# A change to a kernel

A Trainium2 kernel in Tile. Each change is traced through the code before it is run; then its result is given, and at the end why.

## The inputs

From the reference program:

~~~python
kernel_name = 'mk_seq_postln_d1_jaxref_r8_3449e5'
~~~

The reference program's inputs, by name, type and shape:

~~~text
L0_attn_x: float32 [2, 1024, 256]
L0_attn_Wq: float32 [256, 256]
L0_attn_Wk: float32 [256, 64]
L0_attn_Wv: float32 [256, 64]
L0_attn_Wo: float32 [256, 256]
L0_ffn_router_w: float32 [8, 256]
L0_ffn_gate_up_proj: float32 [8, 256, 1024]
L0_ffn_down_proj: float32 [8, 512, 256]
L0_ffn_shared_gate_w: float32 [256, 512]
L0_ffn_shared_up_w: float32 [256, 512]
L0_ffn_shared_down_w: float32 [512, 256]
~~~

## The kernel

This version passes the check below. Parts that the changes do not touch are left out, as marked.

~~~python
from contextlib import ExitStack
import concourse.bass as bass
import concourse.tile as tile
from concourse import mybir
from concourse.bass import ts
from concourse.masks import make_identity
from concourse._compat import with_exitstack
F32 = mybir.dt.float32
I32 = mybir.dt.int32
AF = mybir.ActivationFunctionType
ALU = mybir.AluOpType
AX = mybir.AxisListType
PSUM = bass.MemoryType.PSUM
P = 128
N_HEAD = 16
N_KV = 4
REP = N_HEAD // N_KV
HD = 16
PAD = 32
ROW_POS = 0
ROW_MAX = 1
ROW_HEAD = 16
EPS = 1e-5
MASKED = -3.0e38
LEAD = 10
MANUAL = {
# ... lines 27 to 32 left out
def alibi_slopes():
    start = 2.0 ** (-(2.0 ** (-(4 - 3))))
    return [start * start**i for i in range(N_KV)]
# ... lines 36 to 51 left out
):
    nc = tc.nc
    B, T, C = x.shape
    E, _, F2 = gate_up.shape
    FF = F2 // 2
    KC = C // P
    FC = FF // P
    QT = T // P
    NTT = B * QT
    TB = 512
    TPB = TB // P
    HALF = N_KV // 2
    OWN = 2
    NO = NTT - OWN
    QU = 4
    QP = P // QU
    SLOTS = (E * OWN + NO) * P
    ROW = C + 4
    NUM, WT = C, C + 1
    GROUPS = [(0, QT), (QT + TPB, TPB), (QT, TPB)]
# ... lines 72 to 74 left out
    const = ctx.enter_context(tc.tile_pool(name="const", bufs=1))
    stat = ctx.enter_context(tc.tile_pool(name="stat", bufs=4))
    attn_scope = ExitStack()
    acon = attn_scope.enter_context(tc.tile_pool(name="acon", bufs=1))
    xs = const.tile([P, NTT, ROW], F32, tag="xs", name="xs")
    wq_raw = acon.tile([P, KC, C], F32, tag="wq_raw", name="wq_raw")
    wk_raw = acon.tile([P, KC, N_KV * HD], F32, tag="wk_raw", name="wk_raw")
    wv_sb = acon.tile([P, KC, N_KV * HD], F32, tag="wv", name="wv_sb")
    wo_sb = acon.tile([P, KC, C], F32, tag="wo", name="wo_sb")
    rw_raw = acon.tile([E, C], F32, tag="rw_raw", name="rw_raw")
# ... lines 85 to 92 left out
    sh_gu = const.tile([P, KC, F2], F32, tag="sh_gu", name="sh_gu")
    sh_d = const.tile([P, FC, C], F32, tag="sh_d", name="sh_d")
    mnegs = []
    for i in range(2):
        m = acon.tile([P, REP, N_KV, PAD], F32, tag=f"mneg{i}", name=f"mneg{i}")
        nc.gpsimd.memset(m, 0.0)
        mnegs.append(m)
    ident = const.tile([P, P], F32, tag="ident", name="ident")
    make_identity(nc, ident)
    neg_half = const.tile([P, 1], F32, tag="neg_half", name="neg_half")
    nc.gpsimd.memset(neg_half, -0.5)
    wq_r = acon.tile([P, KC, REP, N_KV, HD], F32, tag="wq_r", name="wq_r")
    wk_pad = acon.tile([P, KC, N_KV, PAD], F32, tag="wk_pad", name="wk_pad")
# ... lines 106 to 116 left out
    rowsel = acon.tile([P, 2], F32, tag="rowsel", name="rowsel")
    qbias = acon.tile([P, 1], F32, tag="qbias", name="qbias")
    slopes = acon.tile([P, N_KV], F32, tag="slopes", name="slopes")
# ... lines 120 to 126 left out
    kaug = acon.tile([P, T], F32, tag="kaug", name="kaug")
# ... lines 128 to 131 left out
    causal = acon.tile([P, P], F32, tag="causal", name="causal")
# ... lines 133 to 143 left out
    for b in range(B):
        v = acon.tile([P, QT, N_KV, PAD], F32, tag=f"v{b}", name=f"v_{b}")
# ... lines 146 to 148 left out
    iota_e = const.tile([P, E], F32, tag="iota_e", name="iota_e")
# ... lines 150 to 152 left out
    ones = const.tile([P, P], F32, tag="ones", name="ones")
    nc.gpsimd.memset(ones, 1.0)
    before = const.tile([P, P], F32, tag="before", name="before")
# ... lines 156 to 164 left out
    hot = const.tile([P, NTT, E], F32, tag="hot", name="hot")
    top = const.tile([P, NTT], F32, tag="top", name="top")
    first_e = const.tile([P, NTT], F32, tag="first_e", name="first_e")
    rank_f = const.tile([P, NTT], F32, tag="rank_f", name="rank_f")
    slots = const.tile([P, NTT], I32, tag="slots", name="slots")
    slots2 = const.tile([P, NTT], I32, tag="slots2", name="slots2")
    cum = const.tile([P, NTT + 1, E], F32, tag="cum", name="cum")
    nc.gpsimd.memset(cum[:, 0], 0.0)
    more_e = const.tile([P, NO * QU], I32, tag="more_e", name="more_e")
    how_many = const.tile([P, 1], I32, tag="how_many", name="how_many")
    x1T = const.tile([P, KC, NTT * P], F32, tag="x1T", name="x1T")
    rwT = acon.tile([P, KC, E], F32, tag="rwT", name="rwT")
    logits = const.tile([P, NTT, E], F32, tag="logits", name="logits")
    slot_x = tc.dram_tile([SLOTS, ROW], F32, name="slot_x")
    z_dram = tc.dram_tile([NTT * P, C], F32, name="z_dram")
    slot_xt = slot_x.rearrange("(n p) c -> p n c", p=P)
# ... lines 181 to 184 left out
    def layernorm(t):
        st = stat.tile([P, nc.vector.BN_STATS_DIM], F32, tag="bn", name="bn")
        mv = stat.tile([P, nc.vector.BN_AGGR_DIM], F32, tag="mv", name="mv")
        rstd = stat.tile([P, 1], F32, tag="rstd", name="rstd")
        nc.vector.bn_stats(st, t)
        nc.vector.bn_aggr(mv, st)
        nc.vector.tensor_scalar_add(rstd, mv[:, 1:2], EPS)
        nc.gpsimd.tensor_tensor(rstd, rstd, neg_half, ALU.pow)
        return lambda: nc.vector.tensor_scalar(
            t, t, mv[:, 0:1], rstd, ALU.subtract, ALU.mult
        )
    def scatter(to, rows, index, last, group):
        inst = nc.gpsimd.indirect_dma_start(
            out=to,
            out_offset=bass.IndirectOffsetOnAxis(ap=index, axis=0),
            in_=rows,
            in_offset=None,
            bounds_check=last,
            oob_is_err=False,
        )
        tc.declare_no_dep(inst.ins, group=group, reason="rows differ")
        tc.add_to_no_dep_group(group, inst.ins)
    def scatter_x(tt, index):
        scatter(slot_x, xs[:, tt, :], index, SLOTS - 1, "x")
    with (
        tc.tile_pool(name="xT", bufs=1) as xTp,
        tc.tile_pool(name="qk", bufs=2) as qkp,
        tc.tile_pool(name="probT", bufs=4) as ptp,
        tc.tile_pool(name="rowmax", bufs=2) as mp,
        tc.tile_pool(name="y", bufs=2) as yp,
        tc.tile_pool(name="rt", bufs=1) as rtp,
        tc.tile_pool(name="sh", bufs=1) as shp,
        tc.tile_pool(name="ps_st", bufs=6, space=PSUM) as ps_st,
        tc.tile_pool(name="ps_y", bufs=1, space=PSUM) as ps_y,
        tc.tile_pool(name="ps_m", bufs=1, space=PSUM) as ps_m,
        tc.manual_schedule(engines=MANUAL),
    ):
        qT, kT, xT = {}, {}, {}
        def pj_tile(name):
            return ps_m.tile([P, 512], F32, tag="m", name=name)
        def own_tiles(b, xTb):
            xT[b] = xTb
            kT[b] = qkp.tile([P, T], F32, tag="kT", name=f"kT_{b}")
            qT[b] = qkp.tile([P, REP, T], F32, tag="qT", name=f"qT_{b}")
        def other_rows(b, i, copy):
            copy(qT[b][:, :, i : i + 512], qbias.unsqueeze(2).broadcast_to([P, REP, 512]))
        def project(dst, b, w, cols):
            for c in range(KC):
                nc.tensor.matmul(
                    dst, lhsT=w(c), rhs=xT[b][:, c, cols], start=(c == 0), stop=(c == KC - 1)
                )
        def wq_of(m):
            return lambda c: wq_r[:, c, 2 * m : 2 * m + 2].rearrange("p r g d -> p (r g d)")
        def wk_of(c):
            return wk_pad[:, c].rearrange("p g d -> p (g d)")
        def bank(name):
            return ps_st.tile([P, 512], F32, tag="st", name=name)
        def turn_x(b, i):
            if b not in xT:
                xTb = ptp.tile([P, KC, T], F32, tag="pT", name=f"xT_{b}")
                own_tiles(b, xTb)
                for j in range(0, T, 512):
                    other_rows(b, j, nc.gpsimd.tensor_copy)
            for c in range(KC):
                tp = bank("xtp")
                for j in range(4):
                    nc.tensor.transpose(tp[:, ts(j, P)], xs[:, b * QT + i + j, ts(c, P)], ident)
                nc.scalar.copy(xT[b][:, c, i * P : (i + 4) * P], tp)
        def do_kv(b, i):
# ... lines 254 to 258 left out
            for j in range(4):
                for c in range(KC):
                    nc.tensor.matmul(
                        pv[:, j].rearrange("p g d -> p (g d)"),
                        lhsT=xT[b][:, c, ts(i + j, P)],
                        rhs=wv_sb[:, c, :],
                        start=(c == 0),
# ... lines 266 to 268 left out
        def do_q(b, i):
            cols = slice(i * P, (i + 4) * P)
            stage = ptp.tile([P, N_KV, 512], F32, tag="pT", name="q_all")[:, :2]
            for m in range(2):
                pj = bank("qpj")
                project(pj, b, wq_of(m), cols)
                if (b, i) == (0, 0) and m == 1:
                    nc.vector.tensor_copy(stage[:, m], pj)
                else:
                    nc.scalar.copy(stage[:, m], pj)
            to = qT[b].rearrange("p (m r) t -> p r m t", r=2)
            for r in range(2):
                for g in range(N_KV):
                    row = (r * N_KV + g) * HD
                    nc.sync.dma_start(
                        out=to[g * PAD + ROW_HEAD : g * PAD + ROW_HEAD + HD, r, :, cols],
                        in_=stage[row : row + HD],
                    )
        halves = [(b, i) for b in range(B) for i in range(0, QT, 4)][1:]
        def projections():
            pieces = []
            for h, after in zip(halves, [*halves[1:], None]):
                if h != halves[0]:
                    pieces.append((14, lambda h=h: do_kv(*h)))
                if after:
                    pieces.append((4, lambda h=after: turn_x(*h)))
                pieces.append((14, lambda h=h: do_q(*h)))
            return pieces
        def first_projections():
            own_tiles(0, xTp.tile([P, KC, T], F32, tag="xT", name="xT_0"))
# ... lines 299 to 303 left out
            for c in range(KC):
                tp = bank("xtp0")
                for j in range(4):
                    nc.tensor.transpose(tp[:, ts(j, P)], xs[:, j, ts(c, P)], ident)
                nc.scalar.copy(xT[0][:, c, cols], tp)
            other_rows(0, 0, nc.scalar.copy)
            other_rows(0, 512, nc.gpsimd.tensor_copy)
# ... lines 311 to 314 left out
        def s_units(b, qt):
            units, done = [], 0
            while done <= qt:
                n = 4 if qt + 1 - done >= 4 else 2 if qt + 1 - done >= 2 else 1
                units = [(r, 4 // n, done, n) for r in range(0, REP, 4 // n)] + units
                done += n
            return [(b, qt, *u) for u in units]
        rowmax, parts = {}, {}
        def start_s(unit, h, j):
            b, qt, r0, nr, key, n = unit
            if (b, qt) not in rowmax:
                rowmax[b, qt] = (
                    mp.tile([P, N_KV, REP, P], F32, tag="diag", name="diag"),
                    mp.tile([P, N_KV, REP, 4], F32, tag="past", name="past", bufs=6),
                )
                parts[b, qt] = {qt: 0}
            if key != qt:
                parts[b, qt].setdefault(key, len(parts[b, qt]))
            g = h * HALF + j
            rows = slice(g * PAD, (g + 1) * PAD)
            sp = bank("s_ps")
            return sp, [
                lambda r=r: nc.tensor.matmul(
                    sp[:, r * n * P : (r + 1) * n * P],
                    lhsT=qT[b][rows, r0 + r, ts(qt, P)],
                    rhs=kT[b][rows, key * P : (key + n) * P],
                    start=True,
                    stop=True,
# ... lines 343 to 345 left out
        def end_s(unit, h, sp, last):
# ... lines 347 to 363 left out
            for j in range(HALF):
                to, block = diag[:, h * HALF + j, heads], sp[j][:, :, past_n * P :]
                if j == 0:
                    bound = causal.unsqueeze(1).broadcast_to([P, nr, P])
                    nc.vector.tensor_tensor(to, block, bound, ALU.min)
                else:
                    nc.scalar.copy(to, block)
            if r0 + nr < REP or not last:
# ... lines 372 to 381 left out
            for g in range(N_KV):
                at(
                    slot + (1 + g // 2 if slot < 0 or (b and qt < 2) else 2 + g),
                    lambda g=g: nc.vector.tensor_reduce(
                        past[:, g, :, 0], diag[:, g], AX.X, ALU.max, negate=True
# ... lines 387 to 389 left out
        def join_maxima(b, qt):
            past = rowmax.pop((b, qt))[1]
            nc.vector.tensor_reduce(
                mnegs[qt % 2][:, :, :, ROW_MAX].rearrange("p r g -> p g r"),
                past[:, :, :, : len(parts[b, qt])],
                AX.X,
                ALU.min,
            )
        def spread_maxima(b, qt):
            mT = ps_m.tile([P, REP, P], F32, tag="m", name="mT")
            for r in range(REP):
                nc.tensor.transpose(
                    mT[:, r, :], mnegs[qt % 2][:, r].rearrange("p g d -> p (g d)"), ident
                )
            q = mp.tile([P, REP, P], F32, tag="qS", name="qS")
            nc.vector.tensor_add(q, qT[b][:, :, ts(qt, P)], mT)
            qS[b, qt] = q
        probs, yTs = {}, {}
        def start_t(b, qt, kt, h, j):
            g = h * HALF + j
            rows = slice(g * PAD, (g + 1) * PAD)
            tp = bank("t_ps")
            return tp, [
                lambda: nc.tensor.matmul(
                    tp,
                    lhsT=kT[b][rows, ts(kt, P)],
                    rhs=qS[b, qt][rows].rearrange("p r q -> p (r q)"),
                    start=True,
                    stop=True,
                )
            ]
        def end_t(b, qt, kt, h, tp):
            if (b, qt, kt) not in probs:
                if kt == qt:
                    p = ptp.tile([P, N_KV, 512], F32, tag="pD", name="pD", bufs=2)
                else:
                    p = ptp.tile([P, N_KV, 512], F32, tag="pT", name="pT")
# ... lines 427 to 443 left out
            at(
                slot + (3 + h if qt >= 3 else 1),
                lambda: nc.scalar.activation(p, p, AF.Exp),
            )
        def product(b, qt, kt, start, stop):
            p = probs.pop((b, qt, kt))
            if start:
                yTs[b, qt] = ps_y.tile([P, 512], F32, tag="y", name="yT")
# ... lines 452 to 459 left out
            if stop:
                posts.append([slot + 1, finish(b, qt)])
                posts[-1].append(next(posts[-1][1]))
        def small_tile(shape, name):
            if bursts_left:
                return ps_m.tile(shape, F32, tag="m", name=name)
            return ps_st.tile(shape, F32, tag="st", name=name)
        def finish(b, qt):
            tt = b * QT + qt
            y_raw = yp.tile([P, REP, P], F32, tag="y_raw", name="y_raw")
            y_n = yp.tile([P, N_KV, REP, HD], F32, tag="y_n", name="y_n")
            y_nT = yp.tile([P, KC, P], F32, tag="y_nT", name="y_nT")
            nc.scalar.copy(y_raw.rearrange("p r q -> p (r q)"), yTs.pop((b, qt)))
            yield 2, 1
            yq = small_tile([P, REP, N_KV, PAD], "yq")
            for r in range(REP):
                nc.tensor.transpose(yq[:, r].rearrange("p g d -> p (g d)"), y_raw[:, r, :], ident)
            rs = stat.tile([P, REP, N_KV], F32, tag="rs", name="rs")
# ... lines 478 to 482 left out
            )
            yield 1, 2 if s_queue else 1
            tp = small_tile([P, KC, P], "ytp")
            for c in range(KC):
                nc.tensor.transpose(
                    tp[:, c, :], y_n.rearrange("p g r d -> p (g r d)")[:, ts(c, P)], ident
                )
            nc.scalar.copy(y_nT, tp)
# ... lines 491 to 498 left out
            def end_norm():
                if norm:
                    norm.pop()()
            if s_queue:
                at(slot + 2, end_norm)
                yield 1, 4
            else:
                end_norm()
                yield 1, 1 + slot % 2
            end_norm()
            tp = small_tile([P, KC, P], "x1tp")
            for c in range(KC):
                nc.tensor.transpose(tp[:, c, :], xs[:, tt, ts(c, P)], ident)
            nc.scalar.copy(x1T[:, :, ts(tt, P)], tp)
            yield 2, 1
            lg = small_tile([P, E], "lg")
            for c in range(KC):
                nc.tensor.matmul(
                    lg,
                    lhsT=x1T[:, c, ts(tt, P)],
                    rhs=rwT[:, c, :],
                    start=(c == 0),
# ... lines 521 to 524 left out
        def route(k, spread):
# ... lines 526 to 554 left out
            nc.tensor.matmul(
                rank2, lhsT=before, rhs=hot_.rearrange("p t e -> p (t e)"), start=True, stop=False
            )
            nc.tensor.matmul(
# ... lines 559 to 564 left out
            place_f = rtp.tile([P, QT, E], F32, tag="place_f", name="place_f")[:, :n]
            slot_f = rtp.tile([P, QT], F32, tag="slot_f", name="slot_f")[:, :n]
            past_f = rtp.tile([P, QT], F32, tag="past_f", name="past_f")[:, :n]
# ... lines 568 to 571 left out
            nc.vector.tensor_scalar(
                past_f, rank_, float(OWN * P), float(SLOTS), ALU.is_ge, ALU.mult
            )
            nc.vector.tensor_scalar(first_, first_, float(E), float(OWN * P), ALU.add, ALU.mult)
            nc.vector.tensor_add(slot_f, rank_, first_)
            nc.vector.tensor_add(slot_f, slot_f, past_f)
# ... lines 578 to 582 left out
        def shared_pieces(tb):
            h = []
            def gate_and_up(f):
                if not h:
                    h.append(mp.tile([P, FC, TB], F32, tag="diag", name="h_sh"))
                gu = [bank("gu_sh") for k in range(2)]
                for k in range(2):
                    for c in range(KC):
                        col = k * FF + f * P
                        nc.tensor.matmul(
                            gu[k],
                            lhsT=sh_gu[:, c, col : col + P],
                            rhs=x1T[:, c, ts(tb, TB)],
                            start=(c == 0),
                            stop=(c == KC - 1),
                        )
                th = shp.tile([P, TB], F32, tag="th", name="th")
                nc.scalar.activation(th, gu[0], AF.Tanh, scale=0.5)
                nc.vector.scalar_tensor_tensor(
                    h[0][:, f], th, 1.0, gu[0], ALU.add, ALU.mult
                )
                nc.vector.scalar_tensor_tensor(
                    h[0][:, f], h[0][:, f], 0.5, gu[1], ALU.mult, ALU.mult
                )
            def down(i):
                dp = bank("dp_sh").rearrange("p (j c) -> p j c", c=C)
                for j in range(2):
                    for f in range(FC):
                        nc.tensor.matmul(
                            dp[:, j],
                            lhsT=h[0][:, f, ts(i + j, P)],
                            rhs=sh_d[:, f, :],
                            start=(f == 0),
                            stop=(f == FC - 1),
                        )
                for j in range(2):
                    tt = tb * TPB + i + j
                    z = shp.tile([P, C], F32, tag="z", name="z_sh", bufs=2)
                    nc.vector.tensor_add(z, xs[:, tt, :C], dp[:, j])
                    nc.sync.dma_start(out=z_dram[ts(tt, P), :], in_=z)
            return [lambda f=f: gate_and_up(f) for f in range(FC)] + [
                lambda i=i: down(i) for i in range(0, TPB, 2)
            ]
        order = [(0, qt) for qt in range(QT)] + [(1, qt) for qt in reversed(range(QT))]
        steps, first = [], {}
        for b, qt in order:
            first[b, qt] = len(steps)
            steps += [(b, qt, kt) for kt in [qt, *range(qt)]]
        s_queue = [u for b, qt in order for u in s_units(b, qt)]
        slot = 0
# ... lines 633 to 635 left out
        tail = [p for tb in (0, 1, 3) for p in shared_pieces(tb)]
        def at(when, what):
            deferred.append((when, what))
        def run(*bursts):
            bursts = [list(m) for m in bursts]
            while any(bursts):
                for m in bursts:
                    for mm in m[:1]:
                        mm()
                    del m[:1]
        def after_burst():
            for d in [d for d in deferred if d[0] <= slot]:
                deferred.remove(d)
                d[1]()
        def advance(p):
            p[2] = next(p[1], None)
            if p[2] is None:
                posts.remove(p)
            else:
                p[0] = slot + p[2][1]
        def pieces(room, many=False):
            while True:
                for p in posts:
                    if p[0] <= slot and p[2][0] <= room:
                        if p[2][0] and not many:
                            room = 0
                        advance(p)
                        break
                else:
                    return
        def maxima():
            n = 0
            for k in order:
                if slot == 2 * first[k] - 4:
                    join_maxima(*k)
                if slot == 2 * first[k] - 3:
                    spread_maxima(*k)
                    n += 1
            return n
        def start_route(spread):
            nonlocal routed
            if routed < len(GROUPS):
                t0, k = GROUPS[routed]
                if seen.issuperset(range(t0, t0 + k)):
                    posts.append([slot + 1, route(routed, spread)])
                    posts[-1].append(next(posts[-1][1]))
                    routed += 1
        def gap(room):
            nonlocal slot
            after_burst()
            start_route(True)
            full = bool(products) and products[0][0] <= slot
            if full:
                product(*products.pop(0)[1])
            if maxima() or (full and len(posts) < 2):
                room = 0
            pieces(room)
            slot += 1
        def wide_gap():
# ... lines 695 to 697 left out
            if products and products[0][0] <= slot + 1:
                product(*products.pop(0)[1])
            if not maxima():
                pieces(4)
            slot += 1
            after_burst()
            if tail:
                tail.pop(0)()
            if not maxima():
                pieces(4)
            slot += 1
        def last_gap():
            nonlocal slot
            slot += 1
            after_burst()
            start_route(False)
            while products:
                product(*products.pop(0)[1])
            pieces(4, many=True)
            if tail:
                tail.pop(0)()
            slot += 1
        first_projections()
        rps = ps_m.tile([P, KC, E], F32, tag="m", name="rps")
        for c in range(KC):
            nc.tensor.transpose(rps[:, c, :], rw_raw[:, ts(c, P)], ident[:E, :E])
        nc.vector.tensor_copy(rwT, rps)
        fill = projections()
        total = left = sum(p[0] for p in fill)
        slot = -LEAD
        for k in range(LEAD):
            unit = s_queue.pop(0)
            sps = [[start_s(unit, h, j) for j in range(HALF)] for h in range(2)]
            run(*[m for hs in sps for _, m in hs])
            for h in range(2):
                end_s(unit, h, [sp for sp, _ in sps[h]], h == 1)
            while fill and left * LEAD > total * (LEAD - 1 - k):
                left -= fill[0][0]
                fill.pop(0)[1]()
            gap(0)
        nc.sync.dma_start(out=sh_gu[:, :, :FF], in_=sh_gate.rearrange("(c p) f -> p c f", p=P))
        nc.sync.dma_start(out=sh_gu[:, :, FF:], in_=sh_up.rearrange("(c p) f -> p c f", p=P))
        nc.sync.dma_start(out=sh_d, in_=sh_down.rearrange("(c p) n -> p c n", p=P))
        empty = shp.tile([P, ROW], F32, tag="th", name="empty")
        nc.gpsimd.memset(empty, 0.0)
        nc.gpsimd.memset(empty[:, NUM : NUM + 1].bitcast(I32), NTT * P)
        nc.sync.dma_start(out=slot_xt, in_=empty.unsqueeze(1).broadcast_to([P, SLOTS // P, ROW]))
        for n, (b, qt, kt) in enumerate(steps):
            last = n + 1 == len(steps) or steps[n + 1][:2] != (b, qt)
            made = []
            if kt != qt:
                made.append((2 * n + 2, (b, qt, kt, kt == 0, False)))
            if last:
                ready = max(2 * n + 2, 2 * first[b, qt] + (7 if qt >= 3 else 4))
                made.append((ready, (b, qt, qt, qt == 0, True)))
            if s_queue:
                unit = s_queue.pop(0)
                for h in range(2):
                    t, s = [], []
                    for j in range(HALF):
                        t.append(start_t(b, qt, kt, h, j))
                        s.append(start_s(unit, 1 - h, j))
                    run(t[0][1], s[0][1], t[1][1], s[1][1])
                    end_t(b, qt, kt, h, [tp for tp, _ in t])
# ... lines 762 to 764 left out
                    gap(6)
            else:
                t = [[start_t(b, qt, kt, h, j) for j in range(HALF)] for h in range(2)]
                run(*[m for hs in t for _, m in hs])
                for h in range(2):
                    end_t(b, qt, kt, h, [tp for tp, _ in t[h]])
                products += made
                wide_gap()
        bursts_left = False
        while products or posts or routed < len(GROUPS):
            last_gap()
        after_burst()
        for piece in tail:
            piece()
    attn_scope.close()
    with (
        tc.tile_pool(name="wgu", bufs=1) as wgup,
        tc.tile_pool(name="zt", bufs=1) as zp,
        tc.tile_pool(name="h", bufs=2) as hp,
        tc.tile_pool(name="act", bufs=2) as actp,
        tc.tile_pool(name="slot", bufs=4) as slp,
        tc.tile_pool(name="ps_gu", bufs=2, space=PSUM) as ps_gu,
        tc.tile_pool(name="ps_d", bufs=2, space=PSUM) as ps_d,
        tc.tile_pool(name="ps_t", bufs=2, space=PSUM) as ps_t,
        tc.tile_pool(name="rt2", bufs=1) as rtp,
        tc.manual_schedule(engines=MANUAL),
    ):
        def load(e, tag="", bufs=4):
            gu = wgup.tile([P, KC, F2], F32, tag=f"wgu{tag}", name="wgu", bufs=bufs)
            d = wgup.tile([P, FC, C], F32, tag=f"wd{tag}", name="wd", bufs=bufs + (bufs > 1))
            if isinstance(e, int):
                e = slice(e, e + 1)
            nc.sync.dma_start(out=gu, in_=gate_up[e].rearrange("e (c p) f -> p (e c) f", p=P))
            nc.sync.dma_start(out=d, in_=down[e].rearrange("e (c p) n -> p (e c) n", p=P))
            return gu, d
        zts = []
        for i in range(4):
            z = zp.tile([P, OWN, C], F32, tag=f"zt{i}", name=f"zt{i}")
            nc.gpsimd.memset(z, 0.0)
            zts.append(z)
        def place_more():
            upto = rtp.tile([P, E, E], F32, tag="upto", name="upto")
            nc.gpsimd.memset(upto, 1.0)
            nc.gpsimd.affine_select(
                out=upto,
                in_=upto,
                pattern=[[1, E], [-1, E]],
                compare_op=ALU.is_ge,
                fill=0.0,
                base=0,
                channel_multiplier=0,
            )
            def iota(n, step, base, name):
                t = rtp.tile([P, n], F32, tag=name, name=name)
                nc.gpsimd.iota(
                    t,
                    [[step, n]],
                    base=base,
                    channel_multiplier=0,
                    allow_small_or_imprecise_dtypes=True,
                )
                return t
            NQ = NO * QU
            starts = iota(NQ, QP, OWN * P, "starts")
            number = iota(NQ, 1, 0, "number")
            own = iota(E, OWN * P, 0, "own")
            count = ps_t.tile([P, E], F32, tag="t", name="count")
            nc.tensor.matmul(count, lhsT=ones, rhs=cum[:, NTT], start=True, stop=True)
            n_e = rtp.tile([P, E], F32, tag="n_e", name="n_e")
            many = rtp.tile([P, E, NQ], F32, tag="many", name="many")
            ends = rtp.tile([P, E], F32, tag="ends", name="ends")
            begin = rtp.tile([P, E], F32, tag="begin", name="begin")
            pairs = rtp.tile([P, E, E], F32, tag="pairs", name="pairs")
            further = rtp.tile([P, E], F32, tag="further", name="further")
            jump = rtp.tile([P, NTT], F32, tag="jump", name="jump")
            past_f = rtp.tile([P, NTT], F32, tag="past_f", name="past_f")
            place_f = rtp.tile([P, NTT, E], F32, tag="place_a", name="place_a")
            nc.vector.tensor_copy(n_e, count)
            shape = [P, E, NQ]
            nc.vector.tensor_tensor(
                many,
                n_e.unsqueeze(2).broadcast_to(shape),
                starts.unsqueeze(1).broadcast_to(shape),
                ALU.is_gt,
            )
            nc.vector.tensor_reduce(begin, many, AX.X, ALU.add)
            nc.vector.tensor_mul(pairs, upto, begin.unsqueeze(1).broadcast_to([P, E, E]))
            nc.vector.tensor_reduce(ends, pairs, AX.X, ALU.add)
            nc.vector.tensor_sub(begin, ends, begin)
            nc.vector.tensor_scalar(
                further, begin, float(QP), float((E - 1) * OWN * P), ALU.mult, ALU.add
            )
            nc.vector.tensor_sub(further, further, own)
            nc.vector.tensor_mul(
                place_f, hot, further.unsqueeze(1).broadcast_to([P, NTT, E])
            )
            nc.vector.tensor_reduce(jump, place_f, AX.X, ALU.add)
            nc.vector.tensor_add(jump, jump, rank_f)
            nc.vector.tensor_add(jump, jump, first_e)
            nc.vector.tensor_scalar(past_f, rank_f, float(OWN * P), None, ALU.is_lt)
            nc.vector.tensor_scalar_mul(past_f, past_f, float(SLOTS))
            nc.vector.tensor_add(jump, jump, past_f)
            nc.vector.tensor_copy(slots2, jump)
            past_e = rtp.tile([P, NQ, E], F32, tag="many", name="past_e")
            tile_f = rtp.tile([P, NQ], F32, tag="tile_f", name="tile_f")
# ... lines 870 to 880 left out
        def shared(tb):
            xin = x1T[:, :, ts(tb, TB)]
            h = hp.tile([P, FC, TB], F32, tag="h", name="h")
            for f in range(FC):
                gp = ps_gu.tile([P, TB], F32, tag="g", name="gp")
                up = ps_gu.tile([P, TB], F32, tag="u", name="up")
                for dst, off in ((gp, 0), (up, FF)):
                    for c in range(KC):
                        nc.tensor.matmul(
                            dst,
                            lhsT=sh_gu[:, c, off + f * P : off + (f + 1) * P],
                            rhs=xin[:, c, :],
                            start=(c == 0),
                            stop=(c == KC - 1),
                        )
                sg = actp.tile([P, TB], F32, tag="sg", name="sg")
                nc.scalar.activation(sg, gp, AF.Silu)
                nc.vector.tensor_mul(h[:, f, :], sg, up)
            return h
        def shared_down(tb, h):
            for i in range(TPB):
                dp = ps_d.tile([P, C], F32, tag="d", name="dp")
                for f in range(FC):
                    nc.tensor.matmul(
                        dp,
                        lhsT=h[:, f, ts(i, P)],
                        rhs=sh_d[:, f, :],
                        start=(f == 0),
                        stop=(f == FC - 1),
                    )
                tt = tb * TPB + i
                z = actp.tile([P, C], F32, tag="z", name="z")
                nc.vector.tensor_add(z, xs[:, tt, :C], dp)
                nc.sync.dma_start(out=z_dram[ts(tt, P), :], in_=z)
        def fetch(first, n):
            row = slp.tile([P, n, ROW], F32, tag="row", name="row")
            nc.sync.dma_start(out=row, in_=slot_xt[:, first : first + n])
            return row
        def gather_z(k, row, n):
            z = zts[k % 4]
            for i in range(n):
                nc.gpsimd.indirect_dma_start(
                    out=z[:, i],
                    out_offset=None,
                    in_=z_dram,
                    in_offset=bass.IndirectOffsetOnAxis(
                        ap=row[:, i, NUM : NUM + 1].bitcast(I32), axis=0
                    ),
                    bounds_check=NTT * P - 1,
                    oob_is_err=False,
                )
            return z
        def weigh(row, n):
            for i in range(n):
                nc.vector.tensor_scalar_mul(
                    row[:, i, :C], row[:, i, :C], row[:, i, WT : WT + 1]
                )
        def turn(row, n):
            tp = ps_t.tile([P, KC, n, P], F32, tag="t", name="xtp")
            for i in range(n):
                for c in range(KC):
                    nc.tensor.transpose(tp[:, c, i, :], row[:, i, ts(c, P)], ident)
            xT = slp.tile([P, KC, n * P], F32, tag="xT", name="slot_xT", bufs=2)
            nc.scalar.copy(xT, tp.rearrange("p c n q -> p c (n q)"))
            return xT
        def norm_and_store(row, z, n, dps):
            last = []
            for i in range(n):
                dp = dps(i)
                nc.vector.tensor_add(z[:, i], z[:, i], dp)
                last.append(layernorm(z[:, i]))
            for i in range(n):
                last[i]()
                scatter(
                    out.flatten_outer_dims(),
                    z[:, i],
                    row[:, i, NUM : NUM + 1].bitcast(I32),
                    NTT * P - 1,
                    "out",
                )
        def gate_and_up(xT, e):
            h = hp.tile([P, FC, OWN * P], F32, tag="h", name="slot_h")
            for f in range(0, FC, 2):
                gp = ps_gu.tile([P, 2, OWN * P], F32, tag="g", name="gp")
                up = ps_gu.tile([P, 2, OWN * P], F32, tag="u", name="up")
                for dst, off in ((gp, 0), (up, FF)):
                    for j in range(2):
                        for c in range(KC):
                            col = off + (f + j) * P
                            nc.tensor.matmul(
                                dst[:, j],
                                lhsT=ws[e][0][:, c, col : col + P],
                                rhs=xT[:, c, :],
                                start=(c == 0),
                                stop=(c == KC - 1),
                            )
                sg = actp.tile([P, 2, OWN * P], F32, tag="sg", name="sg")
                nc.scalar.activation(sg, gp, AF.Silu)
                nc.vector.tensor_mul(h[:, f : f + 2], sg, up)
            return h
        def down_and_norm(row, z, h, e):
            def dps(i):
                dp = ps_d.tile([P, C], F32, tag="d", name="dp")
                for f in range(FC):
                    nc.tensor.matmul(
                        dp,
                        lhsT=h[:, f, ts(i, P)],
                        rhs=ws[e][1][:, f, :],
                        start=(f == 0),
                        stop=(f == FC - 1),
                    )
                return dp
            norm_and_store(row, z, OWN, dps)
        def gate_and_up_more(xT, ws):
            gp = ps_gu.tile([P, FF], F32, tag="g", name="gp")
            up = ps_gu.tile([P, FF], F32, tag="u", name="up")
            for dst, off in ((gp, 0), (up, FF)):
                for c in range(KC):
                    for k, (gu_q, _) in enumerate(ws):
                        nc.tensor.matmul(
                            dst[ts(k, QP)],
                            lhsT=xT[:, c, ts(k, QP)],
                            rhs=gu_q[:, c, off : off + FF],
                            start=(c == 0),
                            stop=(c == KC - 1),
                        )
            sg = actp.tile([P, FF], F32, tag="sg", name="sg")
            nc.scalar.activation(sg, gp, AF.Silu)
            h = slp.tile([P, FF], F32, tag="more_h", name="more_h", bufs=2)
            nc.vector.tensor_mul(h, sg, up)
            return h
        def turn_h(h):
            tp = ps_t.tile([P, FC, P], F32, tag="t", name="htp")
            for f in range(FC):
                nc.tensor.transpose(tp[:, f, :], h[:, ts(f, P)], ident)
            hT = slp.tile([P, FC, P], F32, tag="hT", name="slot_hT", bufs=2)
            nc.scalar.copy(hT, tp)
            return hT
        def down_and_norm_more(row, z, hT, ws):
            def dps(i):
                dp = ps_d.tile([P, C], F32, tag="d", name="dp")
                for f in range(FC):
                    for k, (_, d_q) in enumerate(ws):
                        nc.tensor.matmul(
                            dp[ts(k, QP)],
                            lhsT=hT[:, f, ts(k, QP)],
                            rhs=d_q[:, f, :],
                            start=(f == 0),
                            stop=(f == FC - 1),
                        )
                return dp
            norm_and_store(row, z, 1, dps)
        def weights_of(j, k):
            e = nc.values_load(
                more_e[0:1, j * QU + k : j * QU + k + 1],
                engines=(mybir.EngineType.SP,),
                min_val=0,
                max_val=E - 1,
                skip_runtime_bounds_check_because="a count of at most E, bounded by E - 1",
            )
            return load(bass.ds(e, 1), f"{k}", 1)
        ws = {e: load(e) for e in range(3)}
        h = shared(2)
        rows = {e: fetch(e * OWN, OWN) for e in range(2)}
        ws[3] = load(3)
        shared_down(2, h)
        weigh(rows[0], OWN)
        zs = {0: gather_z(0, rows[0], OWN)}
        xTs, hTs = {0: turn(rows[0], OWN)}, {}
        again = list(range(NTT))
        quarters = []
        for e in range(E):
            if e + 2 < E:
                rows[e + 2] = fetch((e + 2) * OWN, OWN)
            elif e + 2 == E:
                rows[E] = fetch(E * OWN, 1)
            n = OWN if e + 1 < E else 1
            weigh(rows[e + 1], n)
            hTs[e] = gate_and_up(xTs.pop(e), e)
            if e + 4 < E:
                ws[e + 4] = load(e + 4)
            if 0 < e <= QU:
                quarters.append(weights_of(0, e - 1))
            xTs[e + 1] = turn(rows[e + 1], n)
            if e > 0:
                down_and_norm(rows.pop(e - 1), zs.pop(e - 1), hTs.pop(e - 1), e - 1)
            zs[e + 1] = gather_z(e + 1, rows[e + 1], n)
            if e == 0:
                place_more()
            k = 4 if e == 0 else 3 if e < 3 else 2
            for tt in again[:k]:
                scatter_x(tt, slots2[:, tt : tt + 1])
            del again[:k]
        def more(k, row, z, xT, ws, before=()):
            h = gate_and_up_more(xT, ws)
            for what in before:
                what()
            down_and_norm_more(row, z, turn_h(h), ws)
        def last_own():
            down_and_norm(rows[E - 1], zs[E - 1], hTs.pop(E - 1), E - 1)
        more(E, rows[E], zs[E], xTs.pop(E), quarters, [last_own])
        n = nc.values_load(
            how_many[0:1, 0:1],
            min_val=0,
            max_val=NO * QU,
            skip_runtime_bounds_check_because="a sum of quarters, at most NO * QU by their definition",
        )
        with tc.If(n > QU):
            for j in range(1, NO):
                quarters = [weights_of(j, k) for k in range(QU)]
                row = fetch(E * OWN + j, 1)
                weigh(row, 1)
                z = gather_z(E + j, row, 1)
                more(E + j, row, z, turn(row, 1), quarters)
_INS = [
    "L0_attn_x",
    "L0_attn_Wq",
    "L0_attn_Wk",
    "L0_attn_Wv",
    "L0_attn_Wo",
    "L0_ffn_router_w",
    "L0_ffn_gate_up_proj",
    "L0_ffn_down_proj",
    "L0_ffn_shared_gate_w",
    "L0_ffn_shared_up_w",
    "L0_ffn_shared_down_w",
]
_OUTS = [((2, 1024, 256), "float32")]
def kernel(**inputs):
    import numpy as _np
    import concourse.bacc as _bacc
    import concourse.tile as _tile
    from concourse import mybir as _mybir
    from concourse.bass_utils import run_bass_kernel_spmd as _run
    nc = _bacc.Bacc("TRN2", target_bir_lowering=False, num_devices=1)
    arrays, args = {}, []
    for name in _INS:
        a = _np.ascontiguousarray(inputs[name])
        arrays[f"in_{name}_dram"] = a
        args.append(
            nc.dram_tensor(
# ... lines 1122 to 1124 left out
    for i, (shape, dtype) in enumerate(_OUTS):
        dt = _mybir.dt.from_np(_np.dtype(dtype))
        args.append(nc.dram_tensor(f"out_{i}_dram", shape, dt, kind="ExternalOutput").ap())
    with _tile.TileContext(nc) as tc:
        attn_moe_postln_kernel(tc, *args)
    r = _run(nc, [arrays], core_ids=[0])
    got = tuple(r.results[0][f"out_{i}_dram"] for i in range(len(_OUTS)))
    return got[0]
~~~

## The check

Each version is built for the chip and then run in the instruction-level simulator with its race detector on. The run must end, and the outputs must be finite and agree with the reference within bounds. A version can fail by a data race, a semaphore race, a deadlock, NaN or inf, wrong values, a read of memory that it has not written, or a refusal by the build. The simulator fills memory that was never written with NaN and refuses most reads of bytes that still belong to an earlier tile. Tile gives a tile its slot at its first write; tiles of one tag take their slots in the order in which the code first writes them, while other ready work may be reordered; a deadlock over slots is found when the kernel is built.

## Change 1, to the kernel above

~~~diff
--- before.py
+++ after.py
@@ -789,9 +789,12 @@
         tc.tile_pool(name="rt2", bufs=1) as rtp,
         tc.manual_schedule(engines=MANUAL),
     ):
-        def load(e, tag="", bufs=4):
-            gu = wgup.tile([P, KC, F2], F32, tag=f"wgu{tag}", name="wgu", bufs=bufs)
-            d = wgup.tile([P, FC, C], F32, tag=f"wd{tag}", name="wd", bufs=bufs + (bufs > 1))
+        def load(e, tag="", bufs=4, place=None):
+            if place is None:
+                gu = wgup.tile([P, KC, F2], F32, tag=f"wgu{tag}", name="wgu", bufs=bufs)
+                d = wgup.tile([P, FC, C], F32, tag=f"wd{tag}", name="wd", bufs=bufs)
+            else:
+                gu, d = place
             if isinstance(e, int):
                 e = slice(e, e + 1)
             nc.sync.dma_start(out=gu, in_=gate_up[e].rearrange("e (c p) f -> p (e c) f", p=P))
@@ -912,12 +915,11 @@
                 z = actp.tile([P, C], F32, tag="z", name="z")
                 nc.vector.tensor_add(z, xs[:, tt, :C], dp)
                 nc.sync.dma_start(out=z_dram[ts(tt, P), :], in_=z)
-        def fetch(first, n):
+        def fetch(first, n, queue=nc.scalar):
             row = slp.tile([P, n, ROW], F32, tag="row", name="row")
-            nc.sync.dma_start(out=row, in_=slot_xt[:, first : first + n])
+            queue.dma_start(out=row, in_=slot_xt[:, first : first + n])
             return row
-        def gather_z(k, row, n):
-            z = zts[k % 4]
+        def gather_z(z, row, n):
             for i in range(n):
                 nc.gpsimd.indirect_dma_start(
                     out=z[:, i],
@@ -1041,44 +1043,54 @@
             return load(bass.ds(e, 1), f"{k}", 1)
         ws = {e: load(e) for e in range(3)}
         h = shared(2)
-        rows = {e: fetch(e * OWN, OWN) for e in range(2)}
+        rows = {e: fetch(e * OWN, OWN, nc.sync) for e in range(2)}
         ws[3] = load(3)
+        for i in range(2):
+            d = sh_gu[:, i].rearrange("p (f c) -> p f c", f=FC)
+            ws[4 + i] = load(4 + i, place=(x1T[:, :, ts(i, F2)], d))
         shared_down(2, h)
+        works = [*range(E - 1), E, E - 1]
+        many = {w: OWN if w < E else 1 for w in works}
+        zs, xTs, hTs, quarters = {}, {}, {}, []
+        again = list(range(NTT))
+        def begin(w):
+            zs[w] = gather_z(zts[w % 4], rows[w], many[w])
+        def down_of(w):
+            if w < E:
+                down_and_norm(rows[w], zs[w], hTs[w], w)
+            else:
+                down_and_norm_more(rows[w], zs[w], hTs[w], quarters)
         weigh(rows[0], OWN)
-        zs = {0: gather_z(0, rows[0], OWN)}
-        xTs, hTs = {0: turn(rows[0], OWN)}, {}
-        again = list(range(NTT))
-        quarters = []
-        for e in range(E):
-            if e + 2 < E:
-                rows[e + 2] = fetch((e + 2) * OWN, OWN)
-            elif e + 2 == E:
-                rows[E] = fetch(E * OWN, 1)
-            n = OWN if e + 1 < E else 1
-            weigh(rows[e + 1], n)
-            hTs[e] = gate_and_up(xTs.pop(e), e)
-            if e + 4 < E:
-                ws[e + 4] = load(e + 4)
-            if 0 < e <= QU:
-                quarters.append(weights_of(0, e - 1))
-            xTs[e + 1] = turn(rows[e + 1], n)
-            if e > 0:
-                down_and_norm(rows.pop(e - 1), zs.pop(e - 1), hTs.pop(e - 1), e - 1)
-            zs[e + 1] = gather_z(e + 1, rows[e + 1], n)
-            if e == 0:
+        begin(0)
+        xTs[0] = turn(rows[0], OWN)
+        for i, w in enumerate(works):
+            if i + 2 < len(works):
+                v = works[i + 2]
+                rows[v] = fetch(v * OWN, many[v])
+            if i + 1 < len(works):
+                weigh(rows[works[i + 1]], many[works[i + 1]])
+            if w < E:
+                hTs[w] = gate_and_up(xTs[w], w)
+            else:
+                h = gate_and_up_more(xTs[w], quarters)
+            if i < 2:
+                ws[6 + i] = load(6 + i)
+            if 0 < i <= QU:
+                quarters.append(weights_of(0, i - 1))
+            if i + 1 < len(works):
+                xTs[works[i + 1]] = turn(rows[works[i + 1]], many[works[i + 1]])
+            if i > 0:
+                down_of(works[i - 1])
+            if w == E:
+                hTs[w] = turn_h(h)
+            if i + 1 < len(works):
+                begin(works[i + 1])
+            if i == 0:
                 place_more()
-            k = 4 if e == 0 else 3 if e < 3 else 2
+            k = 4 if i == 0 else 3
             for tt in again[:k]:
                 scatter_x(tt, slots2[:, tt : tt + 1])
             del again[:k]
-        def more(k, row, z, xT, ws, before=()):
-            h = gate_and_up_more(xT, ws)
-            for what in before:
-                what()
-            down_and_norm_more(row, z, turn_h(h), ws)
-        def last_own():
-            down_and_norm(rows[E - 1], zs[E - 1], hTs.pop(E - 1), E - 1)
-        more(E, rows[E], zs[E], xTs.pop(E), quarters, [last_own])
         n = nc.values_load(
             how_many[0:1, 0:1],
             min_val=0,
@@ -1090,8 +1102,10 @@
                 quarters = [weights_of(j, k) for k in range(QU)]
                 row = fetch(E * OWN + j, 1)
                 weigh(row, 1)
-                z = gather_z(E + j, row, 1)
-                more(E + j, row, z, turn(row, 1), quarters)
+                z = gather_z(zts[1 + j % 2], row, 1)
+                h = gate_and_up_more(turn(row, 1), quarters)
+                down_and_norm_more(row, z, turn_h(h), quarters)
+        down_of(E - 1)
 _INS = [
     "L0_attn_x",
     "L0_attn_Wq",
~~~

### Trace

1. The diff, in order.
 - `load` gains `place`; tag `wd` goes from 5 buffers to 4 when `bufs=4`. Quarter tags stay at 1.
 - `fetch` issues on `nc.scalar` by default; `gather_z` takes its tile directly.
 - The first two fetches stay on `nc.sync`. Experts 4 and 5 load into `x1T` halves and `sh_gu[:, i]`.
 - The loop runs over `works`, with the quarter work E before E-1. Loads 6 and 7 move to trips 0 and 1. The `again` counts become 4, 3, 3, 3, 3.
 - The conditional uses `zts[1 + j % 2]`, and `down_of(E - 1)` comes after it.

2. Sizes. `x` is (2, 1024, 256), so C=256, KC=2, NTT=16, NO=14. The loads cover experts 0 to 7, which fits E=8. `gp` of `[P, FF]` F32 in one bank allows FF up to 512; taking 512, F2=1024 and FC=4. `x1T` is [128, 2, 2048], so `ts(0, F2)` and `ts(1, F2)` cover it exactly. `sh_gu[:, i]` has 1024 elements, and `"p (f c) -> p f c"` with f=4 gives [128, 4, 256], the shape of `d`. SBUF use falls by 4 KiB. Closed for shapes and space.

3. Do the placed loads overwrite data still needed? `shared(2)` reads `x1T[:, :, 1024:1536]` and all of `sh_gu`, and is written before the placed loads. The tail pieces for tb 0, 1, 3 were written in the earlier phase. `place_more` reads `cum`, `hot`, `rank_f` and `first_e` in its printed lines, not `x1T`. `shared_down(2)` reads `sh_d`, `h` and `xs`, none of them replaced. The DMA writes go through the same tiles, so Tile records a write-after-read edge to the matmuls. Both tiles are in `const`, so the closing of `attn_scope` does not free them. The line that closes this is `h = shared(2)`, ahead of the loads.

4. Can the placed loads block SP in a cycle? They wait for the matmuls of `shared(2)`. Those need `x1T` and `sh_gu`, written before. The z stores of `shared_down` queue behind the loads and nothing in `shared(2)` needs them. No cycle.

5. Does `wd` with four buffers deadlock? First writes are 0, 1, 2, 3, then 6 and 7. `ws[6]` is written at i=0 and its `d` needs the slot of expert 0, read last by `down_of(0)` at i=1. So SP waits on a reader that stands later in code. What does `down_of(0)` need? `hTs[0]`, `ws[0][1]`, `rows[0]` and `zs[0]`, all earlier. TensorE work before it: `gate_and_up(xTs[1], 1)` with `ws[1]`, loaded earlier, and `turn(rows[2])`. `rows[2]` comes through `queue=nc.scalar`, not behind SP. Had it stayed on SP at i=0, it would still precede load 6.

6. Trip 1: `ws[7]` waits with its `d` for `down_of(1)` at i=2. Before that stands `turn(rows[3])`; `rows[3]` is fetched on ACT at i=1. Then `weights_of(0, 0)` follows on SP, but quarters are first read at i=7. With `rows[4]` at i=2 on ACT as well, nothing on the way to `down_of(1)` sits behind the stalled SP load. The gu slots of 6 and 7 follow `gate_and_up` of 0 and 1, both earlier in code. Placed experts 4 and 5 use no slot. The queue change closes the suspicion.

7. Can ACT fetches now block ACT in a cycle? `rows[3]` at i=1 reads `slot_x` after the four scatters of i=0, which need `slots2` from `place_more`, also at i=0. The row slot: at i the fetch of position i+2 reuses position i-2, finished by `down_of` at i-1. Every wait points to earlier code. No cycle.

8. Is the extra tile fetched complete? `again` drains 4, 7, 10, 13, 16 over i=0 to 4. `works` is 0..6, 8, 7, so work 8 (position 7) is fetched at i=5. All sixteen second scatters precede it. Its quarters, made at i=1 to 4, are ready by i=7. Closed by `k = 4 if i == 0 else 3`.

9. Other rotating tiles. `xT` with 2 buffers: made at i for i+1, its slot was read at i-1. `h` with 2: h at i replaces that of i-2, read at i-1; work 6 is read at i=7 and work 7 writes at i=8. `hTs[8]` is made at the end of i=7 from `turn_h(h)` and read at i=8. The outer `h`, `d` and `many` do not disturb callees, since `place_more` has its own `many` and `begin`.

10. Z tiles: indices go 0,1,2,3,0,1,2,0,3. Work 8 takes `zts[0]` at i=6, after `down_of(4)` at i=5. Work 7 takes `zts[3]` at i=7, after work 3. In the conditional j=1 uses 2, j=2 uses 1, j=3 uses 2, so `zts[3]`, pending for work 7, is untouched. Rows gathered out of bounds keep memset or older finite values, and their scatter is dropped too.

11. Does holding work 7 across the conditional exhaust a tag? `rows[7]` keeps one of four `row` slots until `down_of(E - 1)`. Inside, `row` is made for j=1..13. Slots come from a free pool, so three remain for them: j=1, 2, 3 use those of works 5, 6 and 8, and j=4 can take that of j=1. A strict ring would make j=4 wait for `rows[7]`, which is released only after the block, and the build would find a deadlock. Slot allocation is from the free pool rather than a ring, so this closes, with the remaining doubt here. `hTs[7]` and `ws[7]` use tags that the block never allocates.

12. Is `down_of(E - 1)` right afterwards? The reassigned `quarters` is not read for w < E. Its scatter to `out` covers other token rows than those of the block. The row's `NUM` column is unscaled by `weigh`, which touches only `:C`. The gathers of `z_dram` follow all stores through tracked tile dependencies. Fetching rows on ACT is a plain copy with no cast; by the Trainium skill's page on DMA, both SP and ACT are hardware-generated queues, so this is legal.

13. Weighing. No certain fault appears. The riskiest new accesses are the writes over `x1T` and `sh_gu`, closed by `h = shared(2)` standing before them with tracked edges, and the `wd` wait on later readers, closed by fetches on `nc.scalar`. The residual risk is a slot deadlock over `row` across the conditional. The forecast is a pass.

Verdict before the run: it passes the check (chance of passing: 77 in 100).

### Result

The version deadlocked.

~~~text
DeadlockException: Deadlock detected!
Tile row_5015 (needed by I-4986, BassTileConditionalBlock from kernel.py::1100) is waiting for a slot of tag 'row' (without tag= or offset=, a tile's tag is its name) of pool 'slot' (bufs=4); only 1 of that tag's slots is held (by row_4773), but this control-flow block can't start until as many are free as its body uses.
If the tiles on a line above must be live at the same time, raise bufs= for their tag or give some of them another tag.
  line 1142, in kernel: with _tile.TileContext(nc) as tc:
~~~

## Trying a fix

The message says that the `tc.If(n > QU)` block waits for slots of tag `row` in pool `slot` (bufs=4): one is held by `row_4773`, and the block cannot start until as many are free as its body uses. The body fetches 13 rows for j=1 to 13, so it uses all four. The held row is `rows[7]`: `down_of(E - 1)` is its last reader, and the change put that call after the block. The release thus waits for the block, and the block for the release. Step 11 raised this tag but counted slots tile by tile. The block's rows must not share a tag with a row that stays live. More buffers could enlarge the body's demand too, and moving `down_of(E - 1)` would undo the order. A separate tag for the block's one-tile rows is smallest.

~~~diff
--- before.py
+++ after.py
@@ -916,6 +916,6 @@
                 nc.vector.tensor_add(z, xs[:, tt, :C], dp)
                 nc.sync.dma_start(out=z_dram[ts(tt, P), :], in_=z)
-        def fetch(first, n, queue=nc.scalar):
-            row = slp.tile([P, n, ROW], F32, tag="row", name="row")
+        def fetch(first, n, queue=nc.scalar, tag="row", bufs=4):
+            row = slp.tile([P, n, ROW], F32, tag=tag, name="row", bufs=bufs)
             queue.dma_start(out=row, in_=slot_xt[:, first : first + n])
             return row
@@ -1101,5 +1101,5 @@
             for j in range(1, NO):
                 quarters = [weights_of(j, k) for k in range(QU)]
-                row = fetch(E * OWN + j, 1)
+                row = fetch(E * OWN + j, 1, tag="row_more", bufs=2)
                 weigh(row, 1)
                 z = gather_z(zts[1 + j % 2], row, 1)
~~~

The block then asks for no `row` slot, so `rows[7]` may stay live across it. The other tags that work 7 holds, `h`, `wgu` and `wd`, are not allocated in the body, and `zts[3]` is not used there. Two new slots of 1040 bytes fit in the 4096 bytes that the fifth `wd` buffer gave back. The remaining risk is a second fault hidden so far, in the placed loads or around the block. Chance of passing: 82 in 100.

The patched version passed the check.

The run confirms that the build no longer deadlocks and that outputs agree; the patched version was not run on a chip. The patch cures the fault for the check: `rows[7]` may stay live across the block, whose rows have slots of their own. At most two of the block's rows can now be live at once, where the shared tag had four slots.

## Why change 1 failed

The rule that decides the case comes from the message: a conditional block that allocates all its tiles of a tag in its body starts only when as many of that tag's slots are free as its body uses, so counting slots tile by tile inside the body does not show that the block can start. Before the change, `more(E, rows[E], zs[E], xTs.pop(E), quarters, [last_own])` stood ahead of the `If`, so the last reader of every earlier `row` tile preceded the block and all four slots could come free.

On a chip. The build stops while the instructions are being ordered, so no program exists and nothing reaches a chip.

The trace in hindsight. Step 11 went wrong. It found the right place, `rows[7]` held until `down_of(E - 1)`, and then closed it with "Slot allocation is from the free pool rather than a ring", counting three free slots as enough. Its ring alternative, blocking at j=4, is not the reported mechanism either: the message names the block itself as waiting.

Step 11 also said that `hTs[7]` and `ws[7]` use tags the block never allocates; that holds, and is the very property that `rows[7]` lacked. Step 12 placed `down_of(E - 1)` correctly by data, but did not ask about slots. Step 13 did name a slot deadlock over `row` across the conditional, but only as the residual risk. The two that it ranked as riskiest, the placed loads and the `wd` wait, lie in lines that the patched version leaves unchanged.

To carry over. When a change moves the last reader of a rotating tile past a `tc.If`, check whether the body allocates from the same tag: the block needs its slots free before it starts, so a tile held across it must leave enough free for the whole body or have a tag of its own.
